# A change to a kernel

A Trainium2 kernel in Tile for eight cores. Each change is traced through the code before it is run; then its result is given, and at the end why.

## The inputs

From the reference program:

~~~python
kernel_name = 'mk_adaln_d1_jaxref_r8_f7d8bc'
~~~

The reference program's inputs, by name, type and shape, before any split over the cores:

~~~text
L0_attn_x: bfloat16 [16, 512, 128]
L0_attn_Win: bfloat16 [128, 256]
L0_attn_bin_: bfloat16 [256]
L0_attn_Bp: bfloat16 [256, 16]
L0_attn_Cp: bfloat16 [16, 256]
L0_attn_Dp: bfloat16 [256]
L0_attn_Wout: bfloat16 [256, 128]
L0_attn_bout: bfloat16 [128]
L0_ffn_Wr: bfloat16 [128, 8]
L0_ffn_br: bfloat16 [8]
L0_ffn_W1: bfloat16 [8, 128, 512]
L0_ffn_b1: bfloat16 [8, 512]
L0_ffn_g1: bfloat16 [8, 512]
L0_ffn_be1: bfloat16 [8, 512]
L0_ffn_W2: bfloat16 [8, 512, 128]
L0_ffn_b2: bfloat16 [8, 128]
L0_ffn_g2: bfloat16 [8, 128]
L0_ffn_be2: bfloat16 [8, 128]
L0_c: bfloat16 [16, 128]
L0_wmod: bfloat16 [128, 768]
~~~

## The kernel

This version passes the check below.

~~~python
from concourse import mybir
import concourse.bass as bass
from concourse.libnrt import PhysicalAddress, get_dma_mask_from_physical
ACT = mybir.ActivationFunctionType
ALU = mybir.AluOpType
AX = mybir.AxisListType
ET = mybir.EngineType
BF = mybir.dt.bfloat16
F32 = mybir.dt.float32
U32 = mybir.dt.uint32
EPS = 1e-5
def input_shard_spec():
    cores = ("core_a", "core_b", "hbm")
    return {"L0_attn_x": (cores, None, None), "L0_c": (cores, None)}
def pump(g, n=1):
    for _ in range(n):
        next(g, None)
def kernel(tc, ins, outs):
    nc = tc.nc
    out = outs[0]
    x = ins["L0_attn_x"]
    with (
        nc.allow_non_contiguous_dma(reason="small parameter vectors"),
        tc.sbuf_pool(name="const", bufs=1) as cp,
        tc.sbuf_pool(name="work", bufs=2) as wp,
        tc.sbuf_pool(name="hp", bufs=3) as hp,
        tc.psum_pool(name="psz", bufs=3) as pz,
        tc.psum_pool(name="pst", bufs=1) as pt,
        tc.psum_pool(name="psq", bufs=2) as pq,
        tc.manual_schedule(engines={ET.PE, ET.DVE, ET.Activation, ET.Pool, ET.SP}),
    ):
        def zt(name="z", dt=F32):
            return pz.tile([128, 512], dt, name=name, tag="z")
        x_sb = cp.tile([128, 2, 4, 128], BF, name="x_sb")
        xv = x.rearrange("b (p t) d -> p b t d", t=4)
        rows1 = cp.tile([6, 128], BF, name="rows1")
        rows2 = cp.tile([96, 128], BF, name="rows2")
        wmod = cp.tile([128, 768], BF, name="wmod")
        win = cp.tile([128, 256], BF, name="win")
        wout = cp.tile([128, 2, 128], BF, name="wout")
        bp = cp.tile([128, 2, 16], BF, name="bp")
        cpt = cp.tile([16, 256], BF, name="cpt")
        bout = cp.tile([1, 128], BF, name="bout")
        wr = cp.tile([128, 8], BF, name="wr")
        br = cp.tile([1, 8], BF, name="br")
        w1 = cp.tile([128, 8, 512], BF, name="w1")
        w2 = cp.tile([128, 8, 4, 128], BF, name="w2")
        ebv = cp.tile([8, 2, 128], BF, name="ebv")
        eb2 = cp.tile([16, 128], BF, name="eb2")
        ident = cp.tile([128, 128], BF, name="ident")
        ones = cp.tile([128, 512], BF, name="ones")
        dec = cp.tile([128, 512], F32, name="dec")
        iota8 = cp.tile([128, 8], F32, name="iota8")
        nhalf = cp.tile([128, 8], F32, name="nhalf")
        w2g = cp.tile([128, 8, 4, 130], BF, name="w2g")
        gbd = cp.tile([128, 4, 8, 16], BF, name="gbd")
        def ldw1(e0, n):
            nc.sync.dma_start(out=w1[:, e0 : e0 + n], in_=ins["L0_ffn_W1"][e0 : e0 + n].rearrange("e d f -> d e f"))
        def ldw2(e0, n):
            nc.sync.dma_start(
                out=w2[:, e0 : e0 + n], in_=ins["L0_ffn_W2"][e0 : e0 + n].rearrange("e (c p) d -> p e c d", c=4)
            )
        nc.gpsimd.memset(ident[:], 1.0)
        nc.gpsimd.affine_select(out=ident[:], in_=ident[:], pattern=[[-1, 128]], compare_op=ALU.is_equal, fill=0.0, base=0, channel_multiplier=1)
        nc.sync.dma_start(out=x_sb[:, 0], in_=xv[:, 0])
        nc.scalar.dma_start(out=rows1[0:2], in_=ins["L0_c"][:, :])
        nc.sync.dma_start(out=rows1[2:4], in_=ins["L0_attn_bin_"].rearrange("(j p) -> j p", p=128))
        nc.scalar.dma_start(out=wmod[:], in_=ins["L0_wmod"][:, :])
        nc.gpsimd.dma_start(out=rows1[4:6], in_=ins["L0_attn_Dp"].rearrange("(j p) -> j p", p=128))
        nc.sync.dma_start(out=win[:], in_=ins["L0_attn_Win"][:, :])
        nc.sync.dma_start(out=x_sb[:, 1], in_=xv[:, 1])
        nc.gpsimd.dma_start(out=cpt[:], in_=ins["L0_attn_Cp"][:, :])
        nc.gpsimd.dma_start(out=bp[:], in_=ins["L0_attn_Bp"].rearrange("(j p) s -> p j s", p=128))
        nc.sync.dma_start(out=wout[:], in_=ins["L0_attn_Wout"].rearrange("(j p) d -> p j d", p=128))
        nc.vector.memset(nhalf[:], -0.5)
        nc.vector.memset(ones[:], 1.0)
        nc.vector.memset(dec[:], 0.9)
        nc.sync.dma_start(out=bout[:], in_=ins["L0_attn_bout"].rearrange("(a d) -> a d", a=1))
        for i, n in enumerate(("L0_ffn_b1", "L0_ffn_g1", "L0_ffn_be1")):
            nc.sync.dma_start(out=rows2[32 * i : 32 * i + 32], in_=ins[n].rearrange("e (c p) -> (e c) p", p=128))
        ldw2(0, 1)
        ldw1(0, 1)
        nc.sync.dma_start(out=wr[:], in_=ins["L0_ffn_Wr"][:, :])
        nc.sync.dma_start(out=br[:], in_=ins["L0_ffn_br"].rearrange("(a d) -> a d", a=1))
        ldw2(1, 1)
        ldw1(1, 1)
        ldw2(2, 2)
        ldw1(2, 2)
        ldw2(4, 2)
        ldw2(6, 2)
        ldw1(4, 2)
        ldw1(6, 2)
        for i, n in enumerate(("L0_ffn_g2", "L0_ffn_be2")):
            nc.sync.dma_start(out=ebv[:, i], in_=ins[n][:, :])
        nc.sync.dma_start(out=eb2[8:16], in_=ins["L0_ffn_b2"][:, :])
        sil = cp.tile([128, 2], F32, name="sil")
        sp = cp.tile([128, 3, 2], BF, name="sp")
        rem = cp.tile([128, 2, 2], F32, name="rem")
        mod = cp.tile([128, 4, 2], F32, name="mod")
        sgn = cp.tile([128, 2, 2, 128], F32, name="sgn")
        gab = cp.tile([128, 2, 2, 128], F32, name="gab")
        gat = cp.tile([128, 2, 2, 128], BF, name="gat")
        wws = cp.tile([128, 2, 2, 128], BF, name="wws")
        pvf = cp.tile([128, 2, 2], F32, name="pvf")
        bc = cp.tile([128, 2, 16], F32, name="bc")
        wsc = cp.tile([128, 2], F32, name="wsc")
        wsk = cp.tile([128, 2, 2, 2, 128], BF, name="wsk")
        gbo = cp.tile([1, 2, 128], BF, name="gbo")
        vecf = cp.tile([128, 3, 8, 4], F32, name="vecf")
        tmp = cp.tile([16, 128], BF, name="tmp")
        tab = cp.tile([8, 2, 512], BF, name="tab")
        mg = pq.tile([128, 2, 512], F32, name="mg", tag="Q")
        def clampgate(i):
            g = mg[:, 1, i * 256 : i * 256 + 256]
            f = lambda a: a[:, i].rearrange("p b d -> p (b d)")
            nc.vector.tensor_scalar(f(sgn), g, 0.0, 0.5, ALU.is_ge, ALU.subtract)
            nc.vector.scalar_tensor_tensor(f(gab), f(sgn), 4.0, g, ALU.mult, ALU.mult)
            nc.vector.scalar_tensor_tensor(f(gat), f(gab), 0.5, f(sgn), ALU.max, ALU.mult)
        def mod_gen():
            ct = pt.tile([128, 512], BF, name="ct", tag="T")
            nc.tensor.transpose(ct[:, 0:6], rows1[:], ident[0:6, 0:6])
            nc.scalar.activation(sil[:], ct[:, 0:2], ACT.Silu)
            nc.scalar.copy(pvf[:].rearrange("p a j -> p (a j)"), ct[:, 2:6])
            yield
            nc.gpsimd.tensor_copy(sp[:, 0], sil[:])
            nc.gpsimd.tensor_tensor(rem[:, 0], sil[:], sp[:, 0], ALU.subtract)
            nc.gpsimd.tensor_copy(sp[:, 1], rem[:, 0])
            nc.gpsimd.tensor_tensor(rem[:, 1], rem[:, 0], sp[:, 1], ALU.subtract)
            nc.gpsimd.tensor_copy(sp[:, 2], rem[:, 1])
            for i, j in enumerate((0, 1, 3, 4)):
                for k in range(3):
                    nc.tensor.matmul(mg[:, 0, 2 * i : 2 * i + 2], wmod[:, j * 128 : j * 128 + 128], sp[:, k], start=k == 0, stop=k == 2)
            gmm(0)
            yield
            m_v = mg[:, 0, 0:8].rearrange("p (i b) -> p i b", b=2)
            nc.vector.tensor_copy(mod[:, 0::2], m_v[:, 0::2])
            nc.vector.tensor_scalar(mod[:, 1::2], m_v[:, 1::2], 1.0, None, ALU.add)
            ct2 = pt.tile([128, 512], BF, name="ct2", tag="T")
            for j in range(2):
                nc.tensor.transpose(ct2[:, j * 16 : j * 16 + 16], cpt[:, j * 128 : j * 128 + 128], ident[0:16, 0:16])
            nc.vector.tensor_tensor(bc[:], bp[:], ct2[:, 0:32].rearrange("p (j s) -> p j s", j=2), ALU.mult)
            nc.vector.tensor_reduce(wsc[:], bc[:], AX.X, ALU.add)
            for i in range(2):
                sc = wsc[:] if i == 0 else pvf[:, 1]
                nc.gpsimd.tensor_tensor(wws[:, i], wout[:], sc.unsqueeze(2).broadcast_to([128, 2, 128]), ALU.mult)
            yield
            clampgate(0)
            nc.gpsimd.tensor_tensor(gbo[:], bout[:].unsqueeze(1).broadcast_to([1, 2, 128]), gat[0:1, 0], ALU.mult)
            yield
            for b in range(2):
                nc.vector.tensor_tensor(wsk[:, b].rearrange("p i j d -> p (i j) d"), wws[:].rearrange("p i j d -> p (i j) d"), gat[:, 0, b].unsqueeze(1).broadcast_to([128, 4, 128]), ALU.mult)
                yield
        def gmm(i):
            j = (2, 5)[i]
            for b in range(2):
                for k in range(3):
                    nc.tensor.matmul(
                        mg[:, 1, (2 * i + b) * 128 : (2 * i + b) * 128 + 128],
                        sp[:, k, b : b + 1].to_broadcast([128, 128]),
                        wmod[:, j * 128 : j * 128 + 128],
                        start=k == 0,
                        stop=k == 2,
                    )
        def prep_vec():
            vp = pt.tile([128, 512], BF, name="vp", tag="T")
            nc.tensor.transpose(vp[:, 0:96], rows2[:], ident[0:96, 0:96])
            nc.scalar.copy(vecf[:].rearrange("p i e c -> p (i e c)"), vp[:, 0:96])
            for i in range(2):
                dg = gbd[:].rearrange("p c e m -> p c (e m)")[:, :, 8 * i : 8 * i + 120 : 17]
                nc.gpsimd.tensor_copy(dg, vecf[:, 1 + i].rearrange("p e c -> p c e"))
        def scale_w2(e, eng):
            if eng == "act":
                for c in range(4):
                    nc.scalar.activation(w2g[:, e, c, 0:128], w2[:, e, c], ACT.Copy, scale=vecf[:, 1, e, c : c + 1])
            else:
                eng.tensor_tensor(w2g[:, e, :, 0:128], w2[:, e], vecf[:, 1, e].unsqueeze(2).broadcast_to([128, 4, 128]), ALU.mult)
        def tables_gen():
            tp = pt.tile([128, 512], F32, name="tp_tab", tag="T")
            for e in range(8):
                for c in range(4):
                    nc.tensor.matmul(tp[0:16, 0:128], gbd[:, c, e], w2[:, e, c], start=e == 0 and c == 0, stop=e == 7 and c == 3)
                if e % 2:
                    yield
            for b in range(2):
                nc.vector.tensor_copy(tab[:, b, 0:128], tp[0:8, 0:128])
            nc.vector.tensor_tensor(tmp[:], tp[0:16, 0:128], eb2[:], ALU.add)
            for b in range(2):
                nc.sync.dma_start(out=tab[:, b, 128:256], in_=tmp[8:16])
                nc.gpsimd.tensor_tensor(tab[:, b, 256:384], ebv[:, 0], gat[0:8, 1, b], ALU.mult)
                nc.gpsimd.tensor_tensor(tab[:, b, 384:512], ebv[:, 1], gat[0:8, 1, b], ALU.mult)
        mine = cp.tile([128, 2, 4, 128], BF, name="mine")
        every = cp.tile([128, 2, 8, 4, 128], BF, name="every")
        def rsqrt(out_ap, var_ap, n):
            ve = wp.tile([128, 8], F32, name="ve")
            nc.vector.tensor_scalar(ve[:, :n], var_ap, EPS, None, ALU.add)
            nc.gpsimd.tensor_tensor(out_ap, ve[:, :n], nhalf[:, :n], ALU.pow)
        def ln_gen(src, xsrc, dst, b, name, i, cpy=None):
            mv = wp.tile([128, 4, 2], F32, name=name + "mv")
            st = wp.tile([128, 4, 6], F32, name=name + "st")
            for t in range(4):
                nc.vector.bn_stats(st[:, t], src[:, t])
            for t in range(4):
                nc.vector.bn_aggr(mv[:, t], st[:, t])
            rs = wp.tile([128, 4], F32, name=name + "rs")
            rsqrt(rs[:], mv[:, :, 1], 4)
            if cpy is not None:
                nc.scalar.copy(cpy[:], src)
            yield
            xn = wp.tile([128, 4, 128], BF, name=name + "xn")
            tp = zt(name=name + "tp", dt=BF)
            for t in range(4):
                nc.vector.tensor_scalar(xn[:, t], xsrc[:, t], mv[:, t, 0:1], rs[:, t : t + 1], ALU.subtract, ALU.mult)
                nc.tensor.transpose(tp[:, t * 128 : t * 128 + 128], xn[:, t], ident[:])
            yield
            nc.scalar.activation(dst[:], tp[:], ACT.Identity, bias=mod[:, 2 * i, b : b + 1], scale=mod[:, 2 * i + 1, b : b + 1])
        def phase1(b, R):
            hT = wp.tile([128, 512], BF, name="hT")
            yield from ln_gen(x_sb[:, b], x_sb[:, b], hT, b, "l1", 0)
            yield
            xi = wp.tile([128, 2, 512], BF, name="xi")
            for j in range(2):
                u = zt(name="u")
                nc.tensor.matmul(u[:], win[:, j * 128 : j * 128 + 128], hT[:], start=True, stop=True)
                nc.scalar.activation(xi[:, j], u[:], ACT.Silu, bias=pvf[:, 0, j : j + 1])
            yield
            xpt = pq.tile([128, 2, 512], F32, name="xp", tag="Q")
            xp = xpt[:, 0]
            nc.tensor.matmul(xp, ident[:], x_sb[:, b].rearrange("p t d -> p (t d)"), start=True, stop=False)
            nc.tensor.matmul(xp.rearrange("p (t d) -> p t d", t=4), ones[0:1, 0:128], gbo[:, b].unsqueeze(1).broadcast_to([1, 4, 128]), start=False, stop=False)
            si = zt(name="si")
            siv = si[:].rearrange("d (p t) -> d p t", t=4)
            for j in range(2):
                nc.tensor.matmul(siv, wsk[:, b, 0, j], xi[:, j].rearrange("i (t p) -> i p t", t=4), start=j == 0, stop=j == 1)
            z1 = wp.tile([128, 512], BF, name="z1")
            nc.vector.tensor_tensor_scan(z1[:], dec[:], si[:], 0.0, ALU.mult, ALU.add)
            for t in range(4):
                for j in range(2):
                    nc.tensor.matmul(xp[:, t * 128 : t * 128 + 128], xi[:, j, t * 128 : t * 128 + 128], wsk[:, b, 1, j], start=False, stop=False)
            yield
            z1v = z1[:].rearrange("d (p t) -> d t p", t=4)
            for t in range(4):
                nc.tensor.matmul(xp[:, t * 128 : t * 128 + 128], z1v[:, t], ident[:], start=False, stop=t == 3)
            x1 = wp.tile([128, 4, 128], F32, name="x1")
            x2T = wp.tile([128, 512], BF, name="x2T")
            xp3 = xp.rearrange("p (t d) -> p t d", t=4)
            yield from ln_gen(xp3, x1, x2T, b, "l2", 1, x1)
            R.update(x1=x1, x2T=x2T)
            yield
            lg = zt(name="lg")
            for t in range(4):
                nc.tensor.matmul(lg[:, t * 8 : t * 8 + 8], x2T[:, t * 128 : t * 128 + 128], wr[:], start=True, stop=False)
                nc.tensor.matmul(lg[:, t * 8 : t * 8 + 8], ones[0:1, 0:128], br[:], start=False, stop=True)
            R["lg"] = lg
        def routing(b, R):
            lg = R["lg"]
            ls = wp.tile([128, 4, 8], F32, name="ls")
            nc.vector.tensor_copy(ls[:].rearrange("p t e -> p (t e)"), lg[:, 0:32])
            mx = wp.tile([128, 4, 8], F32, name="mx")
            mi = wp.tile([128, 4, 8], U32, name="mi")
            for t in range(4):
                nc.vector.max(mx[:, t], ls[:, t])
            for t in range(4):
                nc.vector.max_index(mi[:, t], mx[:, t], ls[:, t])
            ix = wp.tile([128, 4, 2], F32, name="ix")
            nc.vector.tensor_copy(ix[:], mi[:, :, 0:2])
            df = wp.tile([128, 4], F32, name="df")
            nc.vector.tensor_tensor(df[:], mx[:, :, 0], mx[:, :, 1], ALU.subtract)
            ab = wp.tile([128, 2, 4], F32, name="ab")
            nc.vector.tensor_tensor(ab[:, 0], ix[:, :, 0], ix[:, :, 1], ALU.min)
            nc.vector.tensor_tensor(ab[:, 1], ix[:, :, 0], ix[:, :, 1], ALU.max)
            sw = wp.tile([128, 4], F32, name="sw")
            nc.vector.tensor_tensor(sw[:], ix[:, :, 0], ix[:, :, 1], ALU.is_lt)
            oh = wp.tile([128, 2, 4, 8], F32, name="oh")
            nc.vector.tensor_tensor(
                oh[:].rearrange("p k t e -> p (k t) e"),
                ab[:].rearrange("p k t -> p (k t)").unsqueeze(2).broadcast_to([128, 8, 8]),
                iota8[:].unsqueeze(1).broadcast_to([128, 8, 8]),
                ALU.is_equal,
            )
            nc.vector.scalar_tensor_tensor(df[:], sw[:], 0.5, df[:], ALU.subtract, ALU.mult)
            gt = wp.tile([128, 2, 4], F32, name="gt")
            nc.scalar.activation(gt[:, 0], df[:], ACT.Tanh)
            R.update(oh=oh, gt=gt)
        def gates_gen(R):
            oh, gt = R["oh"], R["gt"]
            nc.vector.tensor_scalar(gt[:, 1], gt[:, 0], -0.5, 0.5, ALU.mult, ALU.add)
            nc.vector.tensor_scalar(gt[:, 0], gt[:, 0], 0.5, 0.5, ALU.mult, ALU.add)
            ohb = wp.tile([128, 3, 4, 8], BF, name="ohb")
            nc.vector.tensor_copy(ohb[:, 0:2], oh[:])
            gm2 = wp.tile([128, 2, 4, 8], F32, name="gm2")
            nc.vector.tensor_tensor(
                gm2[:].rearrange("p k t e -> p (k t) e"),
                oh[:].rearrange("p k t e -> p (k t) e"),
                gt[:].rearrange("p k t -> p (k t)").unsqueeze(2).broadcast_to([128, 8, 8]),
                ALU.mult,
            )
            nc.vector.tensor_tensor(ohb[:, 2], gm2[:, 0], gm2[:, 1], ALU.add)
            yield
            ohT = wp.tile([8, 3, 512], BF, name="ohT")
            R["ohT"] = ohT
            for k in range(3):
                o_ps = pt.tile([128, 512], BF, name="o_ps", tag="T")
                for t in range(4):
                    nc.tensor.transpose(o_ps[0:8, t * 128 : t * 128 + 128], ohb[:, k, t], ident[:])
                nc.vector.tensor_copy(ohT[:, k], o_ps[0:8, :])
                yield
        hs_split = (3, 2)
        def mm1(b, e, R, H, c):
            if c == 0:
                H["h"] = hp.tile([128, 4, 512], BF, name="h")
                H["hs"] = hp.tile([128, 4, 512], BF, name="hs")
            h, hs = H["h"], H["hs"]
            z = zt(name="zf")
            nc.tensor.matmul(z[:], w1[:, e, c * 128 : c * 128 + 128], R["x2T"][:], start=True, stop=True)
            nc.scalar.activation(h[:, c], z[:], ACT.Relu, bias=vecf[:, 0, e, c : c + 1])
            n = hs_split[b]
            if c == n - 1:
                nc.vector.tensor_tensor(hs[:, 0:n], h[:, 0:n], h[:, 0:n], ALU.mult)
            if c >= n:
                nc.gpsimd.tensor_tensor(hs[:, c], h[:, c], h[:, c], ALU.mult)
        def mm2(e, H, t):
            if t == 0:
                H["Q"] = pq.tile([128, 2, 512], F32, name="Q", tag="Q")
            Q = H["Q"]
            o = (t % 2) * 130
            for c in range(4):
                nc.tensor.matmul(Q[:, t // 2, o : o + 129], H["h"][:, c, t * 128 : t * 128 + 128], w2g[:, e, c, 0:129], start=c == 0, stop=c == 3)
        def mm2s(H):
            Q = H["Q"]
            for t in range(4):
                o = (t % 2) * 130
                for c in range(4):
                    nc.tensor.matmul(Q[:, t // 2, o + 129 : o + 130], H["hs"][:, c, t * 128 : t * 128 + 128], ones[:, 0:1], start=c == 0, stop=c == 3)
        def select(e, H, R, k):
            if e == 0 and k == 0:
                R["S"] = wp.tile([128, 2, 4, 130], F32, name="S")
            S = R["S"]
            Qv = H["Q"][:, :, 0:260].rearrange("p a (b f) -> p a b f", b=2)
            Sv = S[:, k].rearrange("p (a b) f -> p a b f", a=2)
            if e == k:
                nc.vector.tensor_copy(Sv, Qv)
            elif e - k in range(1, 7):
                ohu = R["oh"][:].bitcast(U32)
                mask = ohu[:, k, :, e].rearrange("p (a b) -> p a b", a=2).unsqueeze(3).broadcast_to([128, 2, 2, 130])
                nc.vector.copy_predicated(Sv, mask, Qv)
        def ln2_gen(b, R):
            S, ohT, gt = R["S"], R["ohT"], R["gt"]
            nm = wp.tile([128, 2, 4], F32, name="nm")
            m2 = wp.tile([128, 2, 4], F32, name="m2")
            va = wp.tile([128, 2, 4], F32, name="va")
            rs = wp.tile([128, 2, 4], F32, name="rs")
            r = wp.tile([128, 2, 4, 128], BF, name="r")
            st2 = wp.tile([128, 2, 2, 4], F32, name="st2")
            for k in range(2):
                nc.vector.tensor_scalar(nm[:, k], S[:, k, :, 128], -1.0 / 512, None, ALU.mult)
                nc.vector.tensor_tensor(m2[:, k], nm[:, k], nm[:, k], ALU.mult)
                nc.vector.scalar_tensor_tensor(va[:, k], S[:, k, :, 129], 1.0 / 512, m2[:, k], ALU.mult, ALU.subtract)
                rsqrt(rs[:, k], va[:, k], 4)
                yield
                for th in range(2):
                    T1 = pt.tile([128, 2, 256], F32, name="T1", tag="T")
                    for tt in range(2):
                        t = th * 2 + tt
                        nc.tensor.matmul(T1[:, tt], ohT[:, k, t * 128 : t * 128 + 128], tab[:, b, 0:256], start=True, stop=True)
                    for tt in range(2):
                        t = th * 2 + tt
                        v = wp.tile([128, 128], F32, name="v")
                        nc.vector.scalar_tensor_tensor(v[:], T1[:, tt, 0:128], nm[:, k, t : t + 1], S[:, k, t, 0:128], ALU.mult, ALU.add)
                        v2 = wp.tile([128, 128], F32, name="v2")
                        nc.vector.scalar_tensor_tensor(v2[:], v[:], rs[:, k, t : t + 1], T1[:, tt, 128:256], ALU.mult, ALU.add)
                        nc.scalar.activation(r[:, k, t], v2[:], ACT.Relu, accum_out=st2[:, 0, k, t : t + 1])
                        scr = wp.tile([128, 128], BF, name="scr")
                        nc.scalar.activation(scr[:], r[:, k, t], ACT.Square, accum_out=st2[:, 1, k, t : t + 1])
                        yield
            mm = wp.tile([128, 8], F32, name="mm")
            mq = wp.tile([128, 8], F32, name="mq")
            vb = wp.tile([128, 8], F32, name="vb")
            rs2 = wp.tile([128, 8], F32, name="rs2")
            al = wp.tile([128, 8], F32, name="al")
            nc.vector.tensor_scalar(mm[:], st2[:, 0].rearrange("p k t -> p (k t)"), 1.0 / 128, None, ALU.mult)
            nc.vector.tensor_tensor(mq[:], mm[:], mm[:], ALU.mult)
            nc.vector.scalar_tensor_tensor(vb[:], st2[:, 1].rearrange("p k t -> p (k t)"), 1.0 / 128, mq[:], ALU.mult, ALU.subtract)
            rsqrt(rs2[:], vb[:], 8)
            yield
            nc.vector.tensor_tensor(al[:], rs2[:], gt[:].rearrange("p k t -> p (k t)"), ALU.mult)
            for t in range(4):
                T2 = pt.tile([128, 512], F32, name="T2", tag="T")
                ts = slice(t * 128, t * 128 + 128)
                nc.tensor.matmul(T2[:, 0:128], ohT[:, 0, ts], tab[:, b, 256:384], start=True, stop=True)
                nc.tensor.matmul(T2[:, 128:256], ohT[:, 1, ts], tab[:, b, 256:384], start=True, stop=True)
                nc.tensor.matmul(T2[:, 256:384], ohT[:, 2, ts], tab[:, b, 384:512], start=True, stop=True)
                acc = wp.tile([128, 128], F32, name="acc")
                nc.vector.tensor_tensor(acc[:], R["x1"][:, t], T2[:, 256:384], ALU.add)
                w = wp.tile([128, 2, 128], F32, name="w")
                for k in range(2):
                    u = k * 4 + t
                    nc.vector.scalar_tensor_tensor(w[:, k], r[:, k, t], mm[:, u : u + 1], T2[:, k * 128 : k * 128 + 128], ALU.subtract, ALU.mult)
                nc.vector.scalar_tensor_tensor(acc[:], w[:, 0], al[:, t : t + 1], acc[:], ALU.mult, ALU.add)
                nc.vector.scalar_tensor_tensor(mine[:, b, t], w[:, 1], al[:, 4 + t : 5 + t], acc[:], ALU.mult, ALU.add)
                yield
        Rs = [{}, {}]
        A, B, M, T = phase1(0, Rs[0]), phase1(1, Rs[1]), mod_gen(), tables_gen()
        pump(A)
        pump(M)
        nc.gpsimd.memset(gbd[:], 0.0)
        pump(M)
        pump(B)
        pump(A)
        pump(M)
        pump(A)
        pump(M)
        pump(A)
        pump(M)
        prep_vec()
        pump(A)
        pump(B)
        pump(B)
        pump(M)
        nc.gpsimd.memset(eb2[0:8], 0.0)
        nc.gpsimd.memset(w2g[:, :, :, 128:130], 1.0)
        nc.gpsimd.iota(iota8[:], pattern=[[1, 8]], base=0, channel_multiplier=0, allow_small_or_imprecise_dtypes=True)
        scale_w2(0, nc.gpsimd)
        pump(B)
        pump(A)
        gmm(1)
        pump(T)
        pump(A)
        scale_w2(1, nc.gpsimd)
        pump(A)
        pump(B)
        steps = [(b, e) for b in range(2) for e in range(8)]
        Hs = [{} for _ in steps]
        for c in range(4):
            mm1(0, 0, Rs[0], Hs[0], c)
        pump(A)
        routing(0, Rs[0])
        pump(B)
        clampgate(1)
        def bg0():
            yield from B
            routing(1, Rs[1])
            yield
            yield from T
            yield from gates_gen(Rs[0])
            yield from gates_gen(Rs[1])
        bg = [bg0(), None]
        for s, (b, e) in enumerate(steps):
            if b == 1 and e == 0:
                pump(bg[0], 100)
            for t in range(4):
                if s + 1 < len(steps):
                    mm1(*steps[s + 1], Rs[steps[s + 1][0]], Hs[s + 1], t)
                mm2(e, Hs[s], t)
                if s > 0 and t in (0, 2):
                    select(steps[s - 1][1], Hs[s - 1], Rs[steps[s - 1][0]], t // 2)
                if b == 0:
                    pump(bg[0], 1)
                elif e >= 1:
                    if bg[1] is None:
                        bg[1] = ln2_gen(0, Rs[0])
                    pump(bg[1], 1)
            mm2s(Hs[s])
            if b == 0 and e + 2 < 8:
                scale_w2(e + 2, nc.gpsimd)
        pump(bg[1], 100)
        for k in range(2):
            select(7, Hs[15], Rs[1], k)
        pump(ln2_gen(1, Rs[1]), 100)
        ov = out.rearrange("(r b) (p t) d -> p b r t d", b=2, t=4)
        nc.vector.tensor_copy(every[:, :, 0], mine[:])
        with tc.collective(replica_groups=[list(range(8))], shared_outs=[every[:]], sems=2) as cc:
            for arm in tc.SwitchCoreId([ET.Pool, ET.SP, ET.Activation], n=128):
                pa = arm.pa
                chip0 = pa.phys - pa.phys % 8
                rank = arm.logical % 8
                peers = {PhysicalAddress.from_phys(p, node_id=arm.node_id_4).to_logical() % 8: p for p in range(chip0, chip0 + 8)}
                dst = peers[0]
                dpa = PhysicalAddress.from_phys(dst, node_id=arm.node_id_4)
                if rank == 0:
                    cc.wait_entry_barrier(synchronizes=[every[:]])
                    inc = sum(bin(get_dma_mask_from_physical(peers[r], dst)).count("1") for r in range(1, 8))
                    for b in range(2):
                        cc.wait_inc(cc.sems[b], inc, acquire=[every[:, b]])
                        (nc.sync if b == 0 else nc.scalar).dma_start(out=ov[:, b], in_=every[:, b])
                else:
                    mask = get_dma_mask_from_physical(pa.phys, dst)
                    for b in range(2):
                        cc.remote_dma(every[:, b, rank], mine[:, b], remote_sem=cc.sems[b], pid=dpa.pnc, routing_id=dpa.rid, dma_engine_mask=mask)
~~~

## The check

Each version is built for the chip and then run in the instruction-level simulator with its race detector on. The run must end, and the outputs must be finite and agree with the reference within bounds. A version can fail by a data race, a semaphore race, a deadlock, NaN or inf, wrong values, a read of memory that it has not written, or a refusal by the build. The simulator fills memory that was never written with NaN and refuses most reads of bytes that still belong to an earlier tile. Tile gives a tile its slot at its first write; tiles of one tag take their slots in the order in which the code first writes them, while other ready work may be reordered; a deadlock over slots is found when the kernel is built.

## Change 1, to the kernel above

~~~diff
--- before.py
+++ after.py
@@ -64,13 +64,13 @@
         nc.gpsimd.affine_select(out=ident[:], in_=ident[:], pattern=[[-1, 128]], compare_op=ALU.is_equal, fill=0.0, base=0, channel_multiplier=1)
         nc.sync.dma_start(out=x_sb[:, 0], in_=xv[:, 0])
         nc.scalar.dma_start(out=rows1[0:2], in_=ins["L0_c"][:, :])
-        nc.sync.dma_start(out=rows1[2:4], in_=ins["L0_attn_bin_"].rearrange("(j p) -> j p", p=128))
+        nc.sync.dma_start(out=x_sb[:, 1], in_=xv[:, 1])
         nc.scalar.dma_start(out=wmod[:], in_=ins["L0_wmod"][:, :])
         nc.gpsimd.dma_start(out=rows1[4:6], in_=ins["L0_attn_Dp"].rearrange("(j p) -> j p", p=128))
+        nc.gpsimd.dma_start(out=rows1[2:4], in_=ins["L0_attn_bin_"].rearrange("(j p) -> j p", p=128))
         nc.sync.dma_start(out=win[:], in_=ins["L0_attn_Win"][:, :])
-        nc.sync.dma_start(out=x_sb[:, 1], in_=xv[:, 1])
         nc.gpsimd.dma_start(out=cpt[:], in_=ins["L0_attn_Cp"][:, :])
-        nc.gpsimd.dma_start(out=bp[:], in_=ins["L0_attn_Bp"].rearrange("(j p) s -> p j s", p=128))
+        nc.sync.dma_start(out=bp[:], in_=ins["L0_attn_Bp"].rearrange("(j p) s -> p j s", p=128))
         nc.sync.dma_start(out=wout[:], in_=ins["L0_attn_Wout"].rearrange("(j p) d -> p j d", p=128))
         nc.vector.memset(nhalf[:], -0.5)
         nc.vector.memset(ones[:], 1.0)
@@ -94,8 +94,7 @@
             nc.sync.dma_start(out=ebv[:, i], in_=ins[n][:, :])
         nc.sync.dma_start(out=eb2[8:16], in_=ins["L0_ffn_b2"][:, :])
         sil = cp.tile([128, 2], F32, name="sil")
-        sp = cp.tile([128, 3, 2], BF, name="sp")
-        rem = cp.tile([128, 2, 2], F32, name="rem")
+        wmf = cp.tile([128, 768], F32, name="wmf")
         mod = cp.tile([128, 4, 2], F32, name="mod")
         sgn = cp.tile([128, 2, 2, 128], F32, name="sgn")
         gab = cp.tile([128, 2, 2, 128], F32, name="gab")
@@ -110,8 +109,9 @@
         tmp = cp.tile([16, 128], BF, name="tmp")
         tab = cp.tile([8, 2, 512], BF, name="tab")
         mg = pq.tile([128, 2, 512], F32, name="mg", tag="Q")
+        gsrc = {}
         def clampgate(i):
-            g = mg[:, 1, i * 256 : i * 256 + 256]
+            g = gsrc[i]
             f = lambda a: a[:, i].rearrange("p b d -> p (b d)")
             nc.vector.tensor_scalar(f(sgn), g, 0.0, 0.5, ALU.is_ge, ALU.subtract)
             nc.vector.scalar_tensor_tensor(f(gab), f(sgn), 4.0, g, ALU.mult, ALU.mult)
@@ -120,21 +120,16 @@
             ct = pt.tile([128, 512], BF, name="ct", tag="T")
             nc.tensor.transpose(ct[:, 0:6], rows1[:], ident[0:6, 0:6])
             nc.scalar.activation(sil[:], ct[:, 0:2], ACT.Silu)
+            nc.scalar.copy(wmf[:], wmod[:])
             nc.scalar.copy(pvf[:].rearrange("p a j -> p (a j)"), ct[:, 2:6])
             yield
-            nc.gpsimd.tensor_copy(sp[:, 0], sil[:])
-            nc.gpsimd.tensor_tensor(rem[:, 0], sil[:], sp[:, 0], ALU.subtract)
-            nc.gpsimd.tensor_copy(sp[:, 1], rem[:, 0])
-            nc.gpsimd.tensor_tensor(rem[:, 1], rem[:, 0], sp[:, 1], ALU.subtract)
-            nc.gpsimd.tensor_copy(sp[:, 2], rem[:, 1])
             for i, j in enumerate((0, 1, 3, 4)):
-                for k in range(3):
-                    nc.tensor.matmul(mg[:, 0, 2 * i : 2 * i + 2], wmod[:, j * 128 : j * 128 + 128], sp[:, k], start=k == 0, stop=k == 2)
-            gmm(0)
+                nc.tensor.matmul(mg[:, 0, 2 * i : 2 * i + 2], wmf[:, j * 128 : j * 128 + 128], sil[:], start=True, stop=True)
             yield
             m_v = mg[:, 0, 0:8].rearrange("p (i b) -> p i b", b=2)
             nc.vector.tensor_copy(mod[:, 0::2], m_v[:, 0::2])
             nc.vector.tensor_scalar(mod[:, 1::2], m_v[:, 1::2], 1.0, None, ALU.add)
+            yield
             ct2 = pt.tile([128, 512], BF, name="ct2", tag="T")
             for j in range(2):
                 nc.tensor.transpose(ct2[:, j * 16 : j * 16 + 16], cpt[:, j * 128 : j * 128 + 128], ident[0:16, 0:16])
@@ -143,6 +138,7 @@
             for i in range(2):
                 sc = wsc[:] if i == 0 else pvf[:, 1]
                 nc.gpsimd.tensor_tensor(wws[:, i], wout[:], sc.unsqueeze(2).broadcast_to([128, 2, 128]), ALU.mult)
+            gmm(0)
             yield
             clampgate(0)
             nc.gpsimd.tensor_tensor(gbo[:], bout[:].unsqueeze(1).broadcast_to([1, 2, 128]), gat[0:1, 0], ALU.mult)
@@ -152,15 +148,16 @@
                 yield
         def gmm(i):
             j = (2, 5)[i]
+            g = mg[:, 1, 0:256] if i == 0 else pt.tile([128, 512], F32, name="gb_ps", tag="T")[:, 0:256]
+            gsrc[i] = g
             for b in range(2):
-                for k in range(3):
-                    nc.tensor.matmul(
-                        mg[:, 1, (2 * i + b) * 128 : (2 * i + b) * 128 + 128],
-                        sp[:, k, b : b + 1].to_broadcast([128, 128]),
-                        wmod[:, j * 128 : j * 128 + 128],
-                        start=k == 0,
-                        stop=k == 2,
-                    )
+                nc.tensor.matmul(
+                    g[:, b * 128 : b * 128 + 128],
+                    sil[:, b : b + 1].to_broadcast([128, 128]),
+                    wmf[:, j * 128 : j * 128 + 128],
+                    start=True,
+                    stop=True,
+                )
         def prep_vec():
             vp = pt.tile([128, 512], BF, name="vp", tag="T")
             nc.tensor.transpose(vp[:, 0:96], rows2[:], ident[0:96, 0:96])
@@ -212,7 +209,10 @@
                 nc.vector.tensor_scalar(xn[:, t], xsrc[:, t], mv[:, t, 0:1], rs[:, t : t + 1], ALU.subtract, ALU.mult)
                 nc.tensor.transpose(tp[:, t * 128 : t * 128 + 128], xn[:, t], ident[:])
             yield
-            nc.scalar.activation(dst[:], tp[:], ACT.Identity, bias=mod[:, 2 * i, b : b + 1], scale=mod[:, 2 * i + 1, b : b + 1])
+            if b == 0:
+                nc.vector.tensor_scalar(dst[:], tp[:], mod[:, 2 * i + 1, b : b + 1], mod[:, 2 * i, b : b + 1], ALU.mult, ALU.add)
+            else:
+                nc.scalar.activation(dst[:], tp[:], ACT.Identity, bias=mod[:, 2 * i, b : b + 1], scale=mod[:, 2 * i + 1, b : b + 1])
         def phase1(b, R):
             hT = wp.tile([128, 512], BF, name="hT")
             yield from ln_gen(x_sb[:, b], x_sb[:, b], hT, b, "l1", 0)
@@ -223,16 +223,16 @@
                 nc.tensor.matmul(u[:], win[:, j * 128 : j * 128 + 128], hT[:], start=True, stop=True)
                 nc.scalar.activation(xi[:, j], u[:], ACT.Silu, bias=pvf[:, 0, j : j + 1])
             yield
-            xpt = pq.tile([128, 2, 512], F32, name="xp", tag="Q")
-            xp = xpt[:, 0]
-            nc.tensor.matmul(xp, ident[:], x_sb[:, b].rearrange("p t d -> p (t d)"), start=True, stop=False)
-            nc.tensor.matmul(xp.rearrange("p (t d) -> p t d", t=4), ones[0:1, 0:128], gbo[:, b].unsqueeze(1).broadcast_to([1, 4, 128]), start=False, stop=False)
             si = zt(name="si")
             siv = si[:].rearrange("d (p t) -> d p t", t=4)
             for j in range(2):
                 nc.tensor.matmul(siv, wsk[:, b, 0, j], xi[:, j].rearrange("i (t p) -> i p t", t=4), start=j == 0, stop=j == 1)
             z1 = wp.tile([128, 512], BF, name="z1")
             nc.vector.tensor_tensor_scan(z1[:], dec[:], si[:], 0.0, ALU.mult, ALU.add)
+            xpt = pq.tile([128, 2, 512], F32, name="xp", tag="Q")
+            xp = xpt[:, 0]
+            nc.tensor.matmul(xp, ident[:], x_sb[:, b].rearrange("p t d -> p (t d)"), start=True, stop=False)
+            nc.tensor.matmul(xp.rearrange("p (t d) -> p t d", t=4), ones[0:1, 0:128], gbo[:, b].unsqueeze(1).broadcast_to([1, 4, 128]), start=False, stop=False)
             for t in range(4):
                 for j in range(2):
                     nc.tensor.matmul(xp[:, t * 128 : t * 128 + 128], xi[:, j, t * 128 : t * 128 + 128], wsk[:, b, 1, j], start=False, stop=False)
@@ -304,7 +304,7 @@
                     nc.tensor.transpose(o_ps[0:8, t * 128 : t * 128 + 128], ohb[:, k, t], ident[:])
                 nc.vector.tensor_copy(ohT[:, k], o_ps[0:8, :])
                 yield
-        hs_split = (3, 2)
+        hs_split = (1, 2)
         def mm1(b, e, R, H, c):
             if c == 0:
                 H["h"] = hp.tile([128, 4, 512], BF, name="h")
@@ -314,10 +314,10 @@
             nc.tensor.matmul(z[:], w1[:, e, c * 128 : c * 128 + 128], R["x2T"][:], start=True, stop=True)
             nc.scalar.activation(h[:, c], z[:], ACT.Relu, bias=vecf[:, 0, e, c : c + 1])
             n = hs_split[b]
-            if c == n - 1:
-                nc.vector.tensor_tensor(hs[:, 0:n], h[:, 0:n], h[:, 0:n], ALU.mult)
-            if c >= n:
+            if c < n:
                 nc.gpsimd.tensor_tensor(hs[:, c], h[:, c], h[:, c], ALU.mult)
+            if c == 3:
+                nc.vector.tensor_tensor(hs[:, n:4], h[:, n:4], h[:, n:4], ALU.mult)
         def mm2(e, H, t):
             if t == 0:
                 H["Q"] = pq.tile([128, 2, 512], F32, name="Q", tag="Q")
@@ -325,12 +325,10 @@
             o = (t % 2) * 130
             for c in range(4):
                 nc.tensor.matmul(Q[:, t // 2, o : o + 129], H["h"][:, c, t * 128 : t * 128 + 128], w2g[:, e, c, 0:129], start=c == 0, stop=c == 3)
-        def mm2s(H):
-            Q = H["Q"]
-            for t in range(4):
-                o = (t % 2) * 130
-                for c in range(4):
-                    nc.tensor.matmul(Q[:, t // 2, o + 129 : o + 130], H["hs"][:, c, t * 128 : t * 128 + 128], ones[:, 0:1], start=c == 0, stop=c == 3)
+        def mm2s(H, t):
+            o = (t % 2) * 130
+            for c in range(4):
+                nc.tensor.matmul(H["Q"][:, t // 2, o + 129 : o + 130], H["hs"][:, c, t * 128 : t * 128 + 128], ones[:, 0:1], start=c == 0, stop=c == 3)
         def select(e, H, R, k):
             if e == 0 and k == 0:
                 R["S"] = wp.tile([128, 2, 4, 130], F32, name="S")
@@ -343,7 +341,9 @@
                 ohu = R["oh"][:].bitcast(U32)
                 mask = ohu[:, k, :, e].rearrange("p (a b) -> p a b", a=2).unsqueeze(3).broadcast_to([128, 2, 2, 130])
                 nc.vector.copy_predicated(Sv, mask, Qv)
-        def ln2_gen(b, R):
+        def ttile():
+            return pt.tile([128, 512], F32, name="T", tag="T")
+        def ln2_gen(b, R, ttile):
             S, ohT, gt = R["S"], R["ohT"], R["gt"]
             nm = wp.tile([128, 2, 4], F32, name="nm")
             m2 = wp.tile([128, 2, 4], F32, name="m2")
@@ -358,7 +358,7 @@
                 rsqrt(rs[:, k], va[:, k], 4)
                 yield
                 for th in range(2):
-                    T1 = pt.tile([128, 2, 256], F32, name="T1", tag="T")
+                    T1 = ttile()[:].rearrange("p (a d) -> p a d", a=2)
                     for tt in range(2):
                         t = th * 2 + tt
                         nc.tensor.matmul(T1[:, tt], ohT[:, k, t * 128 : t * 128 + 128], tab[:, b, 0:256], start=True, stop=True)
@@ -384,7 +384,7 @@
             yield
             nc.vector.tensor_tensor(al[:], rs2[:], gt[:].rearrange("p k t -> p (k t)"), ALU.mult)
             for t in range(4):
-                T2 = pt.tile([128, 512], F32, name="T2", tag="T")
+                T2 = ttile()
                 ts = slice(t * 128, t * 128 + 128)
                 nc.tensor.matmul(T2[:, 0:128], ohT[:, 0, ts], tab[:, b, 256:384], start=True, stop=True)
                 nc.tensor.matmul(T2[:, 128:256], ohT[:, 1, ts], tab[:, b, 256:384], start=True, stop=True)
@@ -402,70 +402,71 @@
         A, B, M, T = phase1(0, Rs[0]), phase1(1, Rs[1]), mod_gen(), tables_gen()
         pump(A)
         pump(M)
-        nc.gpsimd.memset(gbd[:], 0.0)
-        pump(M)
         pump(B)
-        pump(A)
-        pump(M)
-        pump(A)
-        pump(M)
-        pump(A)
-        pump(M)
-        prep_vec()
-        pump(A)
+        pump(M)
+        pump(A)
+        pump(M)
+        pump(A)
+        pump(A)
+        pump(M)
+        pump(M)
+        pump(M)
         pump(B)
         pump(B)
-        pump(M)
-        nc.gpsimd.memset(eb2[0:8], 0.0)
+        pump(A)
+        pump(M)
+        nc.gpsimd.memset(gbd[:], 0.0)
+        prep_vec()
+        pump(A)
+        pump(B)
         nc.gpsimd.memset(w2g[:, :, :, 128:130], 1.0)
-        nc.gpsimd.iota(iota8[:], pattern=[[1, 8]], base=0, channel_multiplier=0, allow_small_or_imprecise_dtypes=True)
         scale_w2(0, nc.gpsimd)
         pump(B)
         pump(A)
-        gmm(1)
-        pump(T)
-        pump(A)
-        scale_w2(1, nc.gpsimd)
-        pump(A)
-        pump(B)
+        pump(A)
         steps = [(b, e) for b in range(2) for e in range(8)]
         Hs = [{} for _ in steps]
+        nc.gpsimd.iota(iota8[:], pattern=[[1, 8]], base=0, channel_multiplier=0, allow_small_or_imprecise_dtypes=True)
         for c in range(4):
             mm1(0, 0, Rs[0], Hs[0], c)
         pump(A)
         routing(0, Rs[0])
-        pump(B)
-        clampgate(1)
+        scale_w2(1, nc.gpsimd)
+        nc.gpsimd.memset(eb2[0:8], 0.0)
         def bg0():
             yield from B
+            yield
             routing(1, Rs[1])
+            yield
+            gmm(1)
+            yield
+            clampgate(1)
             yield
             yield from T
             yield from gates_gen(Rs[0])
             yield from gates_gen(Rs[1])
         bg = [bg0(), None]
         for s, (b, e) in enumerate(steps):
+            if s > 0:
+                for k in range(2):
+                    select(steps[s - 1][1], Hs[s - 1], Rs[steps[s - 1][0]], k)
             if b == 1 and e == 0:
                 pump(bg[0], 100)
+                bg[1] = ln2_gen(0, Rs[0], ttile)
             for t in range(4):
                 if s + 1 < len(steps):
                     mm1(*steps[s + 1], Rs[steps[s + 1][0]], Hs[s + 1], t)
                 mm2(e, Hs[s], t)
-                if s > 0 and t in (0, 2):
-                    select(steps[s - 1][1], Hs[s - 1], Rs[steps[s - 1][0]], t // 2)
-                if b == 0:
-                    pump(bg[0], 1)
-                elif e >= 1:
-                    if bg[1] is None:
-                        bg[1] = ln2_gen(0, Rs[0])
-                    pump(bg[1], 1)
-            mm2s(Hs[s])
+                if t >= 2:
+                    mm2s(Hs[s], 2 * t - 4)
+                    mm2s(Hs[s], 2 * t - 3)
+                pump(bg[b], 1)
             if b == 0 and e + 2 < 8:
                 scale_w2(e + 2, nc.gpsimd)
         pump(bg[1], 100)
         for k in range(2):
             select(7, Hs[15], Rs[1], k)
-        pump(ln2_gen(1, Rs[1]), 100)
+        pump(ln2_gen(1, Rs[1], lambda: zt("T")), 100)
         ov = out.rearrange("(r b) (p t) d -> p b r t d", b=2, t=4)
         nc.vector.tensor_copy(every[:, :, 0], mine[:])
         with tc.collective(replica_groups=[list(range(8))], shared_outs=[every[:]], sems=2) as cc:
~~~

### Trace

**1. The hunks in order.**
- Loads: `x_sb[:, 1]` moves earlier on sync, `rows1[2:4]` moves to gpsimd, `bp` moves to sync.
- `sp` and `rem` go; `wmf` [128,768] F32 comes.
- `clampgate` reads `gsrc[i]`. `mod_gen` uses fp32 matmuls, gains a yield, and calls `gmm(0)` later.
- `gmm(1)` writes a tag T tile, `gb_ps`.
- `ln_gen` for b=0 applies the modulation on VectorE.
- `phase1`: the `xp` tile is first written after the scan.
- `hs_split` is (1, 2), with the engine roles exchanged. `mm2s` is split by t.
- `ln2_gen` takes `ttile`.
- The pump order, `select`, `bg0` and the main loop are rearranged.

**2. Loads.** `rows1` still receives rows 0:2, 2:4 and 4:6, each once, before `transpose(ct[:, 0:6], rows1[:]...)`. No load casts, since both sides are used as bf16. Moving `bp` to another queue changes no bytes. Tile attaches the waits to the tiles.

**3. The fp32 modulation.** Who writes `wmf` and `sil`? M1 does: the Silu activation and `nc.scalar.copy(wmf[:], wmod[:])`, both before M1's yield. The matmul in M2 takes `wmf[:, j*128:...]` [128,128] and `sil[:]` [128,2], both F32, into 2 F32 columns. Operand types agree. The removed three-way bf16 split emulated this product, so values stay close. In `gmm`, the stationary operand is `sil[:, b:b+1]` broadcast to 128 columns and the moving operand is a 128-column piece of `wmf`; the output `g[:, b*128:...]` is 128 columns of F32. The partition step stays in dim 0. The four mod groups share a bank, but each is a single start-and-stop matmul, so a later clear of the bits costs nothing: the Trainium skill's PSUM page says `first_mm` clears bits and not data.

**4. Pump order.** Yields of `phase1`: 1 stats, 2 xn and transposes, 3 `dst`, 4 `xi`, 5 `si`/scan/`xp`, 6 z1 and second stats, 7 transposes, 8 `x2T`; a ninth pump runs `lg` to the end. Yields of `mod_gen`: 1 sil, 2 mod matmuls, 3 mod copies, 4 wws and `gmm(0)`, 5 `clampgate(0)` and gbo, 6 wsk b=0, 7 wsk b=1.

The new order is A1 M1 B1 M2 A2 M3 A3 A4 M4 M5 M6 B2 B3 A5 M7, gbd memset, `prep_vec`, A6 B4, w2g memset, `scale_w2(0)`, B5 A7 A8, iota, `mm1(0,0)` four times, A9, `routing(0)`.

Does any read precede its writer?
- A3 needs `mod`: M3 is earlier.
- A5 needs `wsk[:, 0]` and `gbo`: M6 and M5 are earlier.
- B5 needs `wsk[:, 1]`: M7 is earlier.
- `mm1(0, 0)` needs `x2T` and `vecf`: A8 runs `R.update`, and `prep_vec` is earlier.
- `routing(0)` needs `R["lg"]` and `iota8`: A9 and the iota are earlier.
- `scale_w2(0)` needs `vecf`: earlier.

Every read follows its writer in code.

**5. Tag T, one slot.** Could a tile need the slot before the previous tile's last reader? `ct` is read in M1. `ct2` is written and read in M4. `vp` is consumed inside `prep_vec`. In `bg0`, `gmm(1)` writes `gb_ps`, a yield follows, then `clampgate(1)` reads it; only `mm1`, `mm2`, `mm2s`, `select` and `scale_w2` can run across that yield, and none takes tag T. `tp_tab` then runs alone to its last read, and `o_ps` follows. The first `ttile` comes from `ln2_gen(0)`, which starts after `pump(bg[0], 100)` exhausts `bg0`. No circular wait.

**6. Tag Q, two slots of two banks.** The order is `mg`, A's `xp`, B's `xp`, then the step tiles. B's `xp` (B5) needs the slot of `mg`; its last readers are the mod copies (M3) and `clampgate(0)` (M5), both earlier, because `gmm(1)` no longer uses `mg`. Q of step 0 needs A's `xp`, whose readers (`bn_stats` and the copy to `x1`) are in A6. Q of step 1 needs B's `xp`: B6 is pumped at s=0, t=0. Q of step 2 needs Q of step 0, read by `select` at the top of s=1. For s=15, Q of 13 was read at the top of 14. These close.

**7. Tag z, three slots.** The sequence is A2 tp (read A3), A4 two `u`, B2 tp (read B3), A5 si, B4 two `u`, B5 si, A7 tp (read A8), four `zf`, A9 `lg` (read by `routing(0)`). In the loop, B7's tp is written at s=0, t=1 and read at t=2, with one `zf` between. B's `lg` is written at s=0, t=3 and read in `routing(1)` at s=1, t=0, again with one `zf` between. Three slots cover it. `ln2_gen(1)` with `zt("T")` runs after all `zf`; each tile is read within its own iteration. The PSUM total stays 3+1+4 banks.

**8. The squares and `mm2s`.** For b=0, Pool squares c=0 and VectorE squares 1:4 at c=3. For b=1, Pool takes 0 and 1 and VectorE takes 2:4. All four chunks are written once, during the previous step. At t=2, `mm2s` runs for 0 and 1; at t=3 for 2 and 3, each after its own `mm2` created and wrote Q. Columns 129 and 259 are disjoint from 0:129 and 130:259, and each group stops before the next starts in that bank. The sum completes inside the step.

**9. `select` and `ln2_gen`.** At s=1, `select(0, ..., 0)` creates S and copies; k=1 does nothing as e-k is -1. At s=8, `select(7, ..., 1)` finishes S for b=0 before `bg[1]` is made. `select` first needs `oh` of b=1 at s=10, long after `routing(1)`. At s=7, t=0, `mm1` for b=1 needs `x2T`, set at s=0, t=2. `ohT` and `tab` are complete after the 100 pumps. `tab` needs `gat[0:8, 1, b]`, produced by `clampgate(1)` ahead of `yield from T`; `eb2[0:8]` is zeroed before the loop.

**10. New operands.** `tensor_scalar(dst, tp, scale, bias, mult, add)` has one PSUM tensor input and two [128,1] F32 scalars of one dtype; scale index `2*i+1` and bias `2*i` match the activation. `ttile()[:].rearrange(..., a=2)` gives [128,2,256], as T1 was. `clampgate` has one PSUM input per instruction. Pool touches no PSUM in the new lines: its `hs` squares read `h` in SBUF. `wmf` adds 3 KiB per partition, which is small.

**11. `xp` moved after the scan.** The opening start matmul still precedes all accumulating ones; A and B use separate slots, so no other start clears their bank between A5 and A6.

**12. Weighing.** No fault was found. The riskiest new access is `gb_ps` in the single T slot, held across a yield; it closes with `clampgate(1)` placed directly before `yield from T`. Next is B's `xp` in the slot of `mg`, closed by M5 preceding B5. The remaining doubt is a builder rule on a broadcast fp32 stationary operand, which the Trainium skill does not forbid. The forecast is a pass.

Verdict before the run: it passes the check (chance of passing: 86 in 100).

### Result

The version passed the check.

## Why change 1 passed

A near version deadlocked:

~~~text
concourse.bass_interp.DeadlockException: Deadlock detected!
Tile Q_414 (needed by I-415, InstMatmult from kernel.py::324) is waiting for a slot of tag 'Q' (without tag= or offset=, a tile's tag is its name) of pool 'psq' (bufs=2); all of that tag's slots are held by mg_185, xp_330.
If the tiles on a line above must be live at the same time, raise bufs= for their tag or give some of them another tag.
Core 0, ins I-416, InstMatmult from kernel.py::324 deadlocked waiting for instruction I-415, InstMatmult from kernel.py::324 to start in instruction I-416
[cut]
~~~

From that version to this one:

~~~diff
--- before.py
+++ after.py
@@ -110,6 +110,7 @@
         tab = cp.tile([8, 2, 512], BF, name="tab")
         mg = pq.tile([128, 2, 512], F32, name="mg", tag="Q")
+        gsrc = {}
         def clampgate(i):
-            g = mg[:, 1, i * 256 : i * 256 + 256]
+            g = gsrc[i]
             f = lambda a: a[:, i].rearrange("p b d -> p (b d)")
             nc.vector.tensor_scalar(f(sgn), g, 0.0, 0.5, ALU.is_ge, ALU.subtract)
@@ -148,7 +149,9 @@
         def gmm(i):
             j = (2, 5)[i]
+            g = mg[:, 1, 0:256] if i == 0 else pt.tile([128, 512], F32, name="gb_ps", tag="T")[:, 0:256]
+            gsrc[i] = g
             for b in range(2):
                 nc.tensor.matmul(
-                    mg[:, 1, (2 * i + b) * 128 : (2 * i + b) * 128 + 128],
+                    g[:, b * 128 : b * 128 + 128],
                     sil[:, b : b + 1].to_broadcast([128, 128]),
                     wmf[:, j * 128 : j * 128 + 128],
@@ -431,9 +434,10 @@
         scale_w2(1, nc.gpsimd)
         nc.gpsimd.memset(eb2[0:8], 0.0)
-        gmm(1)
         def bg0():
             yield from B
             yield
             routing(1, Rs[1])
+            yield
+            gmm(1)
             yield
             clampgate(1)
~~~

The weak point is tag Q of pool `psq`, with `bufs=2`: `mg`, each batch's `xp` and every step's `Q` share two slots. By the check's rule, a later tile waits at its first write until a slot is released.

In the near version `gmm(1)` and `clampgate(1)` still used `mg`. `clampgate(1)` stood inside `bg0`, after `yield from B` and `routing(1, Rs[1])`, and `bg0` is first pumped after step 0's first `mm2`. The message says `Q_414`, needed by matmul I-415, waits while `mg_185` and `xp_330` hold both slots. `xp_330` is batch 1's: tiles of a tag take their slots in code order, so batch 1's `xp` got one before `Q_414`, and batch 0's is last read before the loop. That `xp` gets its last matmuls only when B is pumped, later in PE's code order than the stuck matmul; its readers wait for those matmuls, and `clampgate(1)` comes after `bn_stats` of that `xp` on VectorE, so neither holder can be released.

The passing version sends `gmm(1)` to `gb_ps` of tag T and stores it in `gsrc`. The last reader of `mg` is then `clampgate(0)`, pumped before B's `xp` is written. B's `xp` reuses the slot of `mg`, and step 0's `Q` takes that of A's `xp`. `gb_ps` is held only from `gmm(1)` to `clampgate(1)` in `bg0`, with no tag T tile between.

The original kernel also kept both gates in `mg`, but issued `clampgate(1)` before the loop.

The trace in hindsight. The forecast was right, and step 6 decided it: the last reader of `mg` is in M5 "because `gmm(1)` no longer uses `mg`". Step 5 closed the new tag T tile.

Slips that change nothing:
- Step 8's squares written "during the previous step" is false for step 0, whose `mm1` calls run before the loop.
- Step 10's "one PSUM input per instruction" is false for the third instruction of `clampgate`, which reads `gab` and `sgn` and has none.
- Step 12's "directly before `yield from T`" is wrong, as a `yield` stands between.

The pass settles the open doubt of step 12 for the build and simulator: a broadcast fp32 stationary operand was accepted. Behaviour on a chip was not run.

To carry over. When a tile's last reader moves into a generator pumped inside a loop, check in code order that the reader comes before the first write of any same-tag tile that needs its slot. If not, under a fixed order as here, issue the reader ahead of that write, raise `bufs=`, or give the tile a tag whose next user comes after that reader.
